# A change to a kernel

A Trainium2 kernel in raw Bass. Each change is traced through the code before it is run; then its result is given, and at the end why.

## The inputs

From the reference program:

~~~python
kernel_name = 'mk_sandwich_d1_jaxref_r8_91a45b'
~~~

The reference program's inputs, by name, type and shape:

~~~text
L0_attn_hidden_states: float32 [4, 512, 512]
L0_attn_q_codes: int32 [512, 4096]
L0_attn_q_scales: float32 [4, 4096]
L0_attn_k_codes: int32 [512, 1024]
L0_attn_k_scales: float32 [4, 1024]
L0_attn_v_codes: int32 [512, 1024]
L0_attn_v_scales: float32 [4, 1024]
L0_attn_o_codes: int32 [4096, 512]
L0_attn_o_scales: float32 [32, 512]
L0_ffn_gate_w: int32 [1376, 512]
L0_ffn_gate_s: float32 [1376]
L0_ffn_up_w: int32 [1376, 512]
L0_ffn_up_s: float32 [1376]
L0_ffn_down_w: int32 [512, 1376]
L0_ffn_down_s: float32 [512]
~~~

## The kernel

This version passes the check below. Parts that the changes do not touch are left out, as marked.

~~~python
import math
from contextlib import ExitStack
import concourse.bass as bass
from concourse import mybir
F32 = mybir.dt.float32
F16 = mybir.dt.float16
I32 = mybir.dt.int32
BF16 = mybir.dt.bfloat16
ALU = mybir.AluOpType
ACT = mybir.ActivationFunctionType
AX = mybir.AxisListType.X
P = 128
NB, S, D = 4, 512, 512
NH, NKV, HD = 32, 8, 128
GS = 128
HG = NH // NKV
KT = D // P
TT = S // P
NT = NB * TT
UNITS = NKV * NB
QW, KW = HG * HD, HD
GW = QW + 2 * KW
DFF = 1376
FT = -(-DFF // P)
FLAST = DFF - (FT - 1) * P
CHUNKS = GW // P
CROWS = NKV * CHUNKS
EXACT = 0
TINY = 1e-30
EPS = 1e-5
X_UP = 16.0
W_UP = 1024.0
P_UP = 4096.0
O_UP = 16.0
H_DOWN = 1.0 / 16.0
QK_UP = 16.0
SCORE_SCALE = float(HD) ** -0.5 / (QK_UP * QK_UP)
MASKED = 2.0 ** 30
NO_MINIMUM = 3.0e38
EXP_UP = math.log(P_UP)
GROUPS = ((3,), (2,), (1, 0))
ORDER = (3, 2, 1, 0)
NG = len(GROUPS)
DONE = (1, 2, 4)
S_AT = {3: (0, 0), 2: (1, 0), 1: (2, 0), 0: (2, 256)}
P_AT = {3: 0, 2: 512, 1: 896, 0: 1152}
PW = 1280
BLOCKS = PW // P
RING = 4
FULL = (("K", "Q0"), ("Q1",), ("Q2", "V"), ("Q3",))
LAST = (("Y0",), ("Y1",), ("Y2", "X0"), ("Y3", "X1"))
START = ("K", "Q0", "Q1", "Q2", "V", "Q3")
ROPED = tuple(piece for piece in START if piece != "V")
def slot_sequence(pieces):
    return ("O0", "O1", "O2") + pieces + ("O3",)
def sequence(slots):
    return tuple(x for pieces in slots for x in slot_sequence(pieces))
ENTRIES = len(sequence(FULL))
def place(slots, h, name):
    return sum(len(slot_sequence(p)) for p in slots[:h]) + slot_sequence(slots[h]).index(name)
def bank_of(U_parity, e):
    return (ENTRIES * U_parity + e) % RING
def pieces_before(U):
    return len(START) * (U + 1)
def outs_before(U):
    return HG * KT * U - 3 * KT
def made(U, r, h, slots):
    return [(U + 1, 1 - r, piece, bank_of(r, place(slots, h, piece)), pieces_before(U) + START.index(piece) + 1)
            for piece in slots[h] if piece[0] in "KVQ"]
def made_before(U, r, h, slots):
    return made(U, r, h - 1, slots) if h else made(U - 1, 1 - r, HG - 1, FULL)
def made_two_before(U, r, h, slots):
    return made(U, r, h - 2, slots) if h > 1 else made(U - 1, 1 - r, HG - 2 + h, FULL)
def rope_index(V, piece):
    return len(ROPED) * V + ROPED.index(piece)
ROPE_BUF = {"K": 0, "Q0": 1, "Q1": 2, "Q2": 0, "Q3": 2}
BUF_USERS = {buf: tuple(piece for piece in ROPED if ROPE_BUF[piece] == buf) for buf in range(3)}
def swaps_landed(V, piece):
    users = BUF_USERS[ROPE_BUF[piece]]
    return 32 * (len(users) * V + users.index(piece) + 1)
def buffer_before(V, piece):
    users = BUF_USERS[ROPE_BUF[piece]]
    at = users.index(piece)
    return rope_index(V, users[at - 1]) + 1 if at else rope_index(V - 1, users[-1]) + 1
def after(eng, sem, value):
    if isinstance(value, int) and value <= 0:
        return
    eng.wait_ge(sem, value)
def flat(ap):
    return ap.rearrange("p a w -> p (a w)")
def layer(nc, x, w_codes, w_scales, o_codes, o_scales,
# ... lines 92 to 94 left out
    with ctx:
        def sem(name):
            return ctx.enter_context(nc.semaphore(name))
        def psum(name, shape):
            return ctx.enter_context(nc.psum_tensor(name, shape, F32))
        def sb(name, shape, dt, where=ctx):
            return where.enter_context(nc.sbuf_tensor(name, shape, dt))
# ... lines 102 to 227 left out
        pt_lo_in = sem("pt_lo_in")
        oq_ps = sem("oq_ps")
        oq_hid = sem("oq_hid")
        oq_lod = sem("oq_lod")
        ot_in = sem("ot_in")
        o_ps = sem("o_ps")
        o_add = sem("o_add")
# ... lines 235 to 253 left out
        def rows_of(t):
            return y[:, t // TT, :, (t % TT) * P:(t % TT + 1) * P]
        def x_rows(t):
            return xs[:, t, :] if t < 2 * TT else y[:, t // TT, t % TT, :]
        def w_product(n):
            return prob[:, n % 2, 0:GW] if isinstance(n, int) and n < KT else w_scale[:, n % 2, :]
        block = ctx.enter_context(nc.Block())
        @block.sync
        def _(sp):
            def load_x(b):
                dst = xs[:, b * TT:(b + 1) * TT, :] if b < 2 else y[:, b, :, :]
                sp.dma_start(dst, x[b].rearrange("(t p) d -> p t d", p=P)).then_inc(x_in[b], 16)
            def load_code(n, buf):
                G, k = (n >> 2) & (NKV - 1), n & (KT - 1)
                sp.dma_start(w_code[:, buf, :],
                             w_codes[bass.ds(G, 1), bass.ds(k * P, P), :].rearrange("a p w -> p (a w)")
                             ).then_inc(w_in[buf], 16)
            def load_scale(n, buf):
                G, k = (n >> 2) & (NKV - 1), n & (KT - 1)
                sp.dma_start(w_scale[:, buf, :],
                             scratch[bass.ds(k, 1), bass.ds(G, 1), :].rearrange("k a w -> (k a) w").to_broadcast([P, GW])
                             ).then_inc(w_in[buf], 16)
            def load_w(n, buf):
                if n < KT + 2:
                    after(sp, w_prod, n - 1)
                else:
                    sp.wait_ge(w_lod, n - 1)
                sp.sem_inc(sp_passed)
                load_code(n, buf)
                load_scale(n, buf)
            def load_o(m):
                after(sp, o_cent, m)
                sp.sem_inc(sp_passed)
                H = m & (NH - 1)
                sp.dma_start(o_code[:, :], o_codes[bass.ds(H * P, P), :]).then_inc(o_in, 16)
            def swap_halves(V, vpar, piece):
                buf = ROPE_BUF[piece]
                after(sp, rot_sum, buffer_before(V, piece))
                sp.sem_inc(sp_passed)
                sp.wait_ge(other_done, rope_index(V, piece) + 1)
                sp.sem_inc(sp_passed)
                sp.dma_start(swap[0:64, buf, :], other[64:128, buf, :]).then_inc(swap_in[buf], 16)
                sp.dma_start(swap[64:128, buf, :], other[0:64, buf, :]).then_inc(swap_in[buf], 16)
            def turn_p_hi(n, hp):
                after(sp, oq_ps, n - 1)
                sp.sem_inc(sp_passed)
                sp.wait_ge(p_hid, n + 1)
                sp.sem_inc(sp_passed)
                sp.dma_start_transpose(pt_hi[:, hp, :, :], p_hi[:, :]).then_inc(pt_hi_in, 16)
            def turn_p_lo(n, hp):
                sp.wait_ge(p_lod, n + 1)
                sp.sem_inc(sp_passed)
                sp.dma_start_transpose(pt_lo[:, hp, :, :], p_lo[:, :]).then_inc(pt_lo_in, 16)
            def turn_o(n, hp):
                after(sp, o_ps, (n - 1) * KT)
                sp.sem_inc(sp_passed)
                sp.wait_ge(oq_lod, (n + 1) * TT)
                sp.sem_inc(sp_passed)
                sp.dma_start_transpose(ot[:, hp, :, :], flat(o_parts[:, :, :])).then_inc(ot_in, 16)
            sp.dma_start(scale_rows, w_scales.rearrange("k g (c j) -> (g c) k j", j=P)).then_inc(rows_in, 16)
            sp.dma_start(keep[:, :], keep_in).then_inc(rows_in, 16)
            for i in range(TT):
                sp.dma_start(xs[:, i, :], x[0, i * P:(i + 1) * P, :]).then_inc(x0_in[i], 16)
            load_code(0, 0)
            sp.wait_ge(rows_made, 1)
            sp.dma_start(scratch.rearrange("k g (c j) -> (g c) k j", j=P), scale_rows).then_inc(rows_out_dma, 16)
            sp.dma_start(ident[:, :], ident_in).then_inc(const_in, 16)
            load_code(1, 1)
            sp.dma_start(col_raw, head_scales).then_inc(cols_in, 16)
            sp.wait_ge(rows_out_dma, 16)
            load_scale(0, 0)
            load_scale(1, 1)
            load_w(2, 0)
            load_w(3, 1)
            for t, src in ((cos, cos_t), (sin, sin_t)):
                sp.dma_start(t[:, :], src).then_inc(table_in, 16)
            sp.wait_ge(mask_zero, 1)
            sp.dma_start(mask[:, S - P:], mask_in).then_inc(table_in, 16)
            load_x(1)
            load_w(4, 0)
            swap_halves(0, 0, "K")
            swap_halves(0, 0, "Q0")
            load_x(2)
            load_o(0)
            swap_halves(0, 0, "Q1")
            sp.dma_start(wo_scale[:, :, :], o_scales).then_inc(wo_in, 16)
            swap_halves(0, 0, "Q2")
            load_x(3)
            load_w(5, 1)
            for t, src in ((gate_f, gate_s), (up_f, up_s)):
                sp.dma_start(t[:, :], src).then_inc(sc_in, 16)
            def load_res(t):
                after(sp, m_res, t - 1)
                sp.dma_start(xres[:, t % 2, :], x[t // TT, (t % TT) * P:(t % TT + 1) * P, :]).then_inc(res_in[t % 2], 16)
            def unit(U, r, slots=FULL, first=False, more=True, last=False):
                for h in range(HG):
                    n = U * HG + h
                    if first and h == 0:
                        swap_halves(0, 0, "Q3")
                    else:
                        for V, vpar, piece, bank, taken in made_before(U, r, h, slots):
                            if piece != "V":
                                swap_halves(V, vpar, piece)
                    turn_p_hi(n, h % 2)
                    turn_p_lo(n, h % 2)
                    if not (first and h < 2):
                        turn_o(n - 2, h % 2)
                    if first:
                        load_o(h + 1)
                    elif h == 0 and not last:
                        load_o(U + HG)
                    if h == 3 and more:
                        load_w(U + 6, r)
                    if last:
                        if h == 0:
                            sp.wait_ge(rot_sum, len(ROPED) * UNITS)
                        load_res(h)
            unit(0, 0, first=True)
            unit(1, 1)
            for U in range(2, UNITS - 2):
                unit(U, U % 2)
            unit(UNITS - 2, 0, more=False)
            unit(UNITS - 1, 1, slots=LAST, more=False, last=True)
            turn_o(UNITS * HG - 2, 0)
            turn_o(UNITS * HG - 1, 1)
            sp.dma_start(down_f[:, :], down_s.rearrange("(a d) -> a d", a=1).to_broadcast([P, D])).then_inc(sc_in, 16)
            for c in range(NB):
                if c + 1 < NB:
                    for i in range(TT):
                        load_res((c + 1) * TT + i)
                for i in range(TT):
                    t = c * TT + i
                    sp.wait_ge(out_rdy, t + 1)
                    sp.dma_start(out[t // TT, (t % TT) * P:(t % TT + 1) * P, :], z[:, i, :]).then_inc(out_dma[i], 16)
            for i in range(TT):
                sp.wait_ge(out_dma[i], 16 * NB)
        @block.gpsimd
        def _(pool):
            pool.memset(mask[:, 0:S - P], 0.0).then_inc(mask_zero, 1)
            pool.memset(minus_half[:, :], -0.5).then_inc(half_set, 1)
            pool.wait_ge(half_set, 1)
            def rstd_batch(b):
                pool.wait_ge(ln_ve, b + 1)
                pool.tensor_tensor(rstd[:, :], ve[:, :], minus_half[:, :], ALU.pow).then_inc(ln_rstd, 1)
            def rope_add(V, vpar, piece, taken):
                buf = ROPE_BUF[piece]
                pool.wait_ge(piece_dve, taken)
                pool.sem_inc(pool_passed)
                pool.wait_ge(swap_in[buf], swaps_landed(V, piece))
                pool.sem_inc(pool_passed)
                pool.tensor_tensor(rot[:, buf, :], rot[:, buf, :], swap[:, buf, :], ALU.add).then_inc(rot_sum, 1)
            def rope_low(V, vpar, piece):
                buf = ROPE_BUF[piece]
                hi, lo = (k_hi[:, vpar, :], k_lo[:, vpar, :]) if piece == "K" else \
                    (q_hi[:, int(piece[1]), :], q_lo[:, int(piece[1]), :])
                pool.wait_ge(rot_hi, rope_index(V, piece) + 1)
                pool.sem_inc(pool_passed)
                pool.tensor_tensor(lo, rot[:, buf, :], hi, ALU.subtract).then_inc(rot_lo, 1)
            def p_low(n, hp):
                after(pool, pt_lo_in, 16 * n)
                pool.sem_inc(pool_passed)
                pool.wait_ge(p_hid, n + 1)
                pool.sem_inc(pool_passed)
                pool.tensor_tensor(p_lo[:, :], prob[:, hp, :], p_hi[:, :], ALU.subtract).then_inc(p_lod, 1)
            def dequant(n, buf):
                pool.wait_ge(w_in[buf], 32 * ((n >> 1) + 1))
                pool.sem_inc(pool_passed)
                centred = w_code[:, buf, :].bitcast(F32)
                pool.tensor_scalar(centred, w_code[:, buf, :], -8.0, W_UP, ALU.add, ALU.mult).then_inc(w_centred, 1)
                pool.wait_ge(w_centred, n - KT)
                pool.sem_inc(pool_passed)
                pool.tensor_tensor(w_product(n), centred, w_scale[:, buf, :], ALU.mult).then_inc(w_prod, 1)
            def start_rope(piece):
                rope_add(0, 0, piece, START.index(piece) + 1)
            rstd_batch(0)
            for b in range(2):
                pool.memset(y[:, b, :, :], 0.0).then_inc(y_zero, 1)
            rstd_batch(1)
            start_rope("K")
            rope_low(0, 0, "K")
            start_rope("Q0")
            rope_low(0, 0, "Q0")
            start_rope("Q1")
            rope_low(0, 0, "Q1")
            start_rope("Q2")
            rstd_batch(2)
            rope_low(0, 0, "Q2")
            def power(q):
                pool.wait_ge(m_ve, q + 1)
                pool.tensor_tensor(rstd[:, q % 4:q % 4 + 1], ve[:, q % 4:q % 4 + 1], minus_half[:, 0:1],
                                   ALU.pow).then_inc(m_rstd, 1)
            def unit(U, r, slots, last=False, first=False):
                for h in range(HG):
                    n = U * HG + h
                    p_low(n, h % 2)
                    if first and h < 2:
                        if h == 1:
                            rope_low(0, 0, "Q3")
                    else:
                        for V, vpar, piece, bank, taken in made_two_before(U, r, h, slots):
                            if piece != "V":
                                rope_low(V, vpar, piece)
                    if first and h == 0:
                        start_rope("Q3")
                        rstd_batch(3)
                    else:
                        for V, vpar, piece, bank, taken in made_before(U, r, h, slots):
                            if piece != "V":
                                rope_add(V, vpar, piece, taken)
                    if h == 1 and not last:
                        dequant(U + 5, 1 - r)
                    if U == 1 and h < 2:
                        pool.wait_ge(xt_ps, NT)
                        pool.memset(y[:, 2 + h, :, :], 0.0).then_inc(y_zero, 1)
                    if 2 <= U < 2 + 2 * KT:
                        dst, src = ((gate_w, gate_t), (up_w, up_t))[U % 2]
                        k, part = (U - 2) // 2, slice(h * DFF // HG, (h + 1) * DFF // HG)
                        pool.dma_start(dst[:, k, part], src[k * P:(k + 1) * P, part]).then_inc(ffn_in, 16)
                    if last and h:
                        power(2 * h - 1)
                    if last:
                        power(2 * h)
            unit(0, 0, FULL, first=True)
            unit(1, 1, FULL)
            pool.wait_ge(xt_lo, NT)
            for U in range(2, UNITS - 2):
                unit(U, U % 2, FULL)
            unit(UNITS - 2, 0, FULL)
            unit(UNITS - 1, 1, LAST, last=True)
            power(2 * TT - 1)
            full = (FT - 1) * P
            pool.wait_ge(oq_ps, UNITS * HG)
            pool.dma_start(down_w[:, 0:FT - 1, :], down_t[0:full, :].rearrange("(k p) f -> p k f", p=P)).then_inc(down_in, 16)
            pool.dma_start(down_w[0:FLAST, FT - 1, :], down_t[full:DFF, :]).then_inc(down_in, 16)
            for q in range(2 * TT, 3 * NT):
                power(q)
        @block.scalar
        def _(act):
            def w_high(n, up=1.0):
                act.wait_ge(w_prod, n + 1)
                act.activation(flat(w_hi[:, bass.ds(n & (2 * KT - 1), 1), :]), w_product(n), ACT.Copy,
                               scale=up).then_inc(w_hid, 1)
            def o_centre(m):
                act.wait_ge(o_in, 16 * (m + 1))
                act.activation(flat(wo[:, bass.ds(m & (2 * HG - 1), 1), :]), o_code[:, :], ACT.Copy,
                               bias=-8.0).then_inc(o_cent, 1)
            def x_high(t, bank):
                act.wait_ge(xt_ps, t + 1)
                act.activation(x_hi[:, :, t * P:(t + 1) * P], bank.rearrange("p (k c) -> p k c", k=KT),
                               ACT.Copy, scale=X_UP).then_inc(xt_hi, 1)
            def xt_high(b):
                for t in range(b * TT, (b + 1) * TT):
                    x_high(t, row_bank[t % 3])
            def rope_high(V, vpar, piece):
                buf = ROPE_BUF[piece]
                if piece == "K":
                    dst = k_hi[:, vpar, :]
                    after(act, s_ps, (V - 1) * HG * NG)
                else:
                    dst = q_hi[:, int(piece[1]), :]
                    after(act, s_ps, ((V - 1) * HG + int(piece[1]) + 1) * NG)
                act.wait_ge(rot_sum, rope_index(V, piece) + 1)
                act.activation(dst, rot[:, buf, :], ACT.Copy).then_inc(rot_hi, 1)
            def v_high(V, vpar, bank, taken):
                act.wait_ge(piece_ps, taken)
                after(act, oq_ps, (V - 1) * HG)
                act.activation(v_hi[:, vpar, :], ps_p[:, bank, :], ACT.Copy,
                               scale=O_UP / (X_UP * W_UP)).then_inc(v_hid, 1)
            def exps(n, hp, g):
                first, count = min(GROUPS[g]), len(GROUPS[g])
                act.wait_ge(low_done, n * TT + DONE[g])
                act.activation(exp_bias[:, hp, first:first + count], low[:, hp, first:first + count], ACT.Copy,
                               bias=EXP_UP).then_inc(bias_done, 1)
                act.wait_ge(bias_done, n * NG + g + 1)
                for i in GROUPS[g]:
                    a, w = P_AT[i], (i + 1) * P
                    act.activation(prob[:, hp, a:a + w], prob[:, hp, a:a + w], ACT.Exp,
                                   bias=exp_bias[:, hp, i:i + 1], scale=-1.0,
                                   accum_out=exp_sum[:, hp, i:i + 1]).then_inc(exp_done, 1)
            def p_high(n, hp):
                after(act, pt_hi_in, 16 * n)
                after(act, p_lod, n)
                act.wait_ge(exp_done, (n + 1) * TT)
                act.activation(p_hi[:, :], prob[:, hp, :], ACT.Copy).then_inc(p_hid, 1)
            def o_norm(n, h):
                act.wait_ge(oq_ps, n + 1)
                act.wait_ge(inv_done, n + 1)
                after(act, ot_in, 16 * n)
                for i in range(TT):
                    act.activation(o_hi[:, i * P:(i + 1) * P], ps_o[:, i * P:(i + 1) * P], ACT.Copy,
                                   scale=inv_sum[:, h, i:i + 1]).then_inc(oq_hid, 1)
            def rows_out(t, bank):
                act.wait_ge(y_ps, t + 1)
                act.activation(rows_of(t), bank.rearrange("p (k c) -> p k c", k=KT), ACT.Copy).then_inc(y_read, 1)
            def xn_high(t, bank):
                act.wait_ge(m_xt, t + 1)
                act.activation(x_hi[:, :, t * P:(t + 1) * P], bank.rearrange("p (k c) -> p k c", k=KT),
                               ACT.Copy, scale=X_UP).then_inc(m_xhi, 1)
            w_high(0, W_UP)
            xt_high(0)
            for n in range(1, KT):
                w_high(n, W_UP)
            xt_high(1)
            rope_high(0, 0, "K")
            act.wait_ge(table_in, 48)
            act.mul(mask[:, S - P:], mask[:, S - P:], -MASKED).then_inc(mask_set, 1)
            rope_high(0, 0, "Q0")
            rope_high(0, 0, "Q1")
            for g in range(NG):
                exps(0, 0, g)
            p_high(0, 0)
            v_high(0, 0, START.index("V") % 2, START.index("V") + 1)
            rope_high(0, 0, "Q2")
            o_centre(0)
            w_high(4, W_UP)
            act.wait_ge(wo_in, 16)
            act.mul(wo_scale[:, :, :], wo_scale[:, :, :], 1.0 / O_UP).then_inc(sc_cv, 1)
            def ffn_scales():
                act.wait_ge(sc_in, 32)
                act.mul(gate_f[:, :], gate_f[:, :], 1.0 / X_UP).then_inc(sc_cv, 1)
                act.mul(up_f[:, :], up_f[:, :], H_DOWN / X_UP).then_inc(sc_cv, 1)
            def unit(U, r, slots, last=False, first=False):
                for h in range(HG):
                    n = U * HG + h
                    if first and h:
                        o_centre(h)
                    if not (first and h < 2):
                        o_norm(n - 2, (h - 2) % HG)
                    if h == 3 and not last:
                        after(act, o_ps, outs_before(U) + 4)
                        o_centre(U + HG)
                    if h == 2 and not last:
                        act.wait_ge(piece_ps, pieces_before(U))
                        w_high(U + 5)
                    more = not (last and h == HG - 1)
                    late_rows = first and h < 2
                    def rows_high(i):
                        x_high((2 + h) * TT + i, ps_p[:, bank_of(0, place(FULL, h, f"O{i}")), :])
                    if more:
                        for g in range(NG):
                            exps(n + 1, (h + 1) % 2, g)
                        if late_rows:
                            for i in range(KT - 1):
                                rows_high(i)
                        p_high(n + 1, (h + 1) % 2)
                    if late_rows:
                        rows_high(3)
                    if first and h == 0:
                        rope_high(0, 0, "Q3")
                    else:
                        for V, vpar, piece, bank, taken in made_before(U, r, h, slots):
                            if piece != "V":
                                rope_high(V, vpar, piece)
                    for V, vpar, piece, bank, taken in made(U, r, h, slots):
                        if piece == "V":
                            v_high(V, vpar, bank, taken)
                    for piece in slots[h]:
                        if piece[0] in "XY":
                            (xn_high if piece[0] == "X" else rows_out)(
                                int(piece[1]), ps_p[:, bank_of(r, place(slots, h, piece)), :])
            unit(0, 0, FULL, first=True)
            unit(1, 1, FULL)
            for U in range(2, UNITS - 2):
                unit(U, U % 2, FULL)
            ffn_scales()
            unit(UNITS - 2, 0, FULL)
            unit(UNITS - 1, 1, LAST, last=True)
            o_norm(UNITS * HG - 2, HG - 2)
            o_norm(UNITS * HG - 1, HG - 1)
            xn_high(TT - 2, ps_p[:, 0, :])
            xn_high(TT - 1, ps_p[:, 1, :])
            act.wait_ge(sc_in, 48)
            act.mul(down_f[:, :], down_f[:, :], 1.0 / H_DOWN).then_inc(sc_cv, 1)
            act.wait_ge(sc_cv, 4)
            def hidden_high(c, f):
                j = c * FT + f
                rows = P if f < FT - 1 else FLAST
                act.wait_ge(hid_done, j + 1)
                after(act, d_ps, c * TT)
                act.activation(h_hi[0:rows, f, :], hid[0:rows, j % 2, :], ACT.Copy).then_inc(h_hid, 1)
            for c in range(NB):
                for f in range(FT):
                    j = c * FT + f
                    rows = P if f < FT - 1 else FLAST
                    if c + 1 < NB and f in (0, 2, 4, 6):
                        rows_out((c + 1) * TT + f // 2, turn_bank[0])
                    if c + 1 < NB and f in (4, 6, 8, 10):
                        xn_high((c + 1) * TT + (f - 4) // 2, turn_bank[1])
                    act.wait_ge(g_ps, j + 1)
                    after(act, hid_done, j - 1)
                    act.activation(silu[0:rows, j % 2, :], gu_bank[2 * (j % 2)][0:rows, :], ACT.Silu,
                                   scale=gate_f[0:rows, f:f + 1]).then_inc(silu_done, 1)
                    if f:
                        hidden_high(c, f - 1)
                hidden_high(c, FT - 1)
        @block.tensor
        def _(pe):
            pe.wait_ge(const_in, 16)
            def turn_x(t, bank):
                rows = x_rows(t)
                pe.wait_ge(ln_done, t + 1)
                for k in range(KT):
                    mm = pe.transpose(bank[:, k * P:(k + 1) * P], rows[:, k * P:(k + 1) * P], ident[:, :])
                mm.then_inc(xt_ps, 1)
            def xt(b):
                for t in range(b * TT, (b + 1) * TT):
                    after(pe, xt_lo, t - 2)
                    turn_x(t, row_bank[t % 3])
            def by_half(weights):
                return weights.rearrange("p (g k) w -> p g k w", g=2)
            def project(V, batch, piece, bank):
                a = QW if piece == "K" else int(piece[1]) * HD
                half = (V >> 2) & 1
                x0 = batch * S
                for k in range(KT):
                    if isinstance(V, int) and V == 0:
                        pe.wait_ge(w_hid if k == EXACT else w_lod, k + 1)
                    wh, wl = (flat(by_half(part)[:, bass.ds(half, 1), k, a:a + HD]) for part in (w_hi, w_lo))
                    xh, xl = x_hi[:, k, x0:x0 + S], x_lo[:, k, x0:x0 + S]
                    pe.matmul(ps_p[:, bank, :], wh, xh, start=(k == 0), stop=False)
                    mm = pe.matmul(ps_p[:, bank, :], wh, xl, start=False, stop=False)
                    if k != EXACT:
                        mm = pe.matmul(ps_p[:, bank, :], wl, xh, start=False, stop=(k == KT - 1))
                mm.then_inc(piece_ps, 1)
            def project_v(V, batch, bank):
                half = (V >> 2) & 1
                x0 = batch * S
                a = QW + KW
                for k in range(KT):
                    wh, wl = (flat(by_half(part)[:, bass.ds(half, 1), k, a:a + HD]) for part in (w_hi, w_lo))
                    for i in range(TT):
                        o = ps_p[:, bank, i * HD:(i + 1) * HD]
                        xh, xl = (part[:, k, x0 + i * P:x0 + (i + 1) * P] for part in (x_hi, x_lo))
                        pe.matmul(o, xh, wh, start=(k == 0 and i == 0), stop=False)
                        pe.matmul(o, xh, wl, start=False, stop=False)
                        mm = pe.matmul(o, xl, wh, start=False, stop=(k == KT - 1 and i == TT - 1))
                mm.then_inc(piece_ps, 1)
            def output(U, h, hp, nt, bank):
                w = flat(by_half(wo)[:, bass.ds((U >> 2) & 1, 1), h, nt * P:(nt + 1) * P])
                pe.matmul(ps_p[:, bank, :], w, flat(ot[:, hp, 0:TT, :]), start=True, stop=False)
                pe.matmul(ps_p[:, bank, :], w, flat(ot[:, hp, TT:2 * TT, :]), start=False, stop=True).then_inc(o_ps, 1)
# ... lines 695 to 707 left out
            def attend(n, upar, hp, v_taken):
# ... lines 709 to 712 left out
                for i in ORDER:
                    o = ps_o[:, i * P:(i + 1) * P]
                    for j in range(i + 1):
# ... lines 716 to 719 left out
                        mm = pe.matmul(o, pl, vh, start=False, stop=(i == ORDER[-1]))
                mm.then_inc(oq_ps, 1)
            def turn_y(t, bank):
                for k in range(KT):
                    mm = pe.transpose(bank[:, k * P:(k + 1) * P],
                                      y[:, t // TT, k, (t % TT) * P:(t % TT + 1) * P], ident[:, :])
                mm.then_inc(y_ps, 1)
            def turn_xn(t, bank):
                pe.wait_ge(m_xn, t + 1)
                for k in range(KT):
                    mm = pe.transpose(bank[:, k * P:(k + 1) * P], xn[:, t % 2, k * P:(k + 1) * P], ident[:, :])
                mm.then_inc(m_xt, 1)
            def start_piece(j):
                after(pe, piece_dve, j - 1)
                if j == 0:
                    pe.wait_ge(xt_lo, TT)
                (project_v(0, 0, j % 2) if START[j] == "V" else project(0, 0, START[j], j % 2))
# ... lines 737 to 745 left out
            start_piece(5)
            def unit(U, b, slots, last=False, first=False):
                r = b % 2
                names = sequence(slots)
                idle = place(slots, 3, "O0") if first else 0
                def bank_free(e):
                    if first and e < RING + idle:
# ... lines 753 to 755 left out
                        if back < 0:
                            pe.wait_ge(piece_dve, len(START))
                            pe.wait_ge(xt_lo, 2 * TT)
                        elif names[back][0] == "O":
                            pe.wait_ge(xt_lo, 2 * TT + sum(q[0] == "O" for q in names[:back + 1]))
                        else:
# ... lines 762 to 772 left out
                    if ahead[0] == "O":
                        after(pe, o_add, outs)
                    elif ahead[0] == "Y":
                        pe.wait_ge(y_read, int(ahead[1]) + 1)
                    elif ahead[0] == "X":
                        pe.wait_ge(m_xlo, int(ahead[1]) + 1)
                    else:
                        pe.wait_ge(piece_dve, pieces)
                def out_tile(n, h, nt):
                    e = place(slots, h, f"O{nt}")
                    if first and h < 2:
                        bank_free(e)
                        turn_x((2 + h) * TT + nt, ps_p[:, bank_of(r, e), :])
                        return
                    if first and h < 3:
                        return
                    bank_free(e)
                    if nt == 0:
                        pe.wait_ge(ot_in, 16 * (n - 2))
                    if h < 3:
                        output(U - 1, h + 1, (h + 1) % 2, nt, bank_of(r, e))
                    else:
                        if first:
                            pe.wait_ge(o_cent, 1)
                        elif b == 0 and nt == 0:
                            pe.wait_ge(o_cent, U + HG)
                        output(U, 0, 0, nt, bank_of(r, e))
                for h in range(HG):
                    n = U * HG + h
                    more = not (last and h == HG - 1)
                    nxt = (n + 1, U, r, h + 1) if h < HG - 1 else (n + 1, U + 1, (r + 1) % 2, 0)
                    if h > 1:
                        attend(n - 2, r, h % 2, pieces_before(U - 1) + START.index("V") + 1)
                    elif not first:
                        attend(n - 2, 1 - r, h % 2, pieces_before(U - 2) + START.index("V") + 1)
                    if more:
                        for g in range(NG):
                            scores(*nxt, g)
                    for nt in range(KT - 1):
                        out_tile(n, h, nt)
                    for piece in slots[h]:
                        e = place(slots, h, piece)
# ... lines 815 to 818 left out
                        if piece[0] == "Y":
                            turn_y(int(piece[1]), bank)
                        elif piece[0] == "X":
                            turn_xn(int(piece[1]), bank)
                        else:
# ... lines 824 to 827 left out
                            else:
                                project(U + 1, (b + 1) % NB, piece, bank_of(r, e))
                    out_tile(n, h, 3)
            unit(0, 0, FULL, first=True)
            unit(1, 1, FULL)
            for U in range(2, UNITS - 1):
                unit(U, U % NB, FULL)
            unit(UNITS - 1, NB - 1, LAST, last=True)
            outs = outs_before(UNITS) + 3 * KT
            def last_output(h, nt, bank):
                if nt == 0:
                    pe.wait_ge(ot_in, 16 * ((UNITS - 1) * HG + h + 1))
                output(UNITS - 1, h, h % 2, nt, bank)
            attend(UNITS * HG - 2, (UNITS - 1) % 2, 0, 0)
            pe.wait_ge(m_xlo, 2)
            pe.wait_ge(y_read, TT)
            pe.wait_ge(o_add, outs - 3 * KT)
            for nt in range(KT):
                last_output(1, nt, nt)
            attend(UNITS * HG - 1, (UNITS - 1) % 2, 1, 0)
            pe.wait_ge(o_add, outs - 3 * KT + 1)
            turn_xn(TT - 2, ps_p[:, 0, :])
# ... lines 850 to 856 left out
            def gate_up(c, f):
                j = c * FT + f
                rows = P if f < FT - 1 else FLAST
                after(pe, silu_done, j - 1)
                after(pe, hid_done, j - 1)
                for w, bank, done in ((gate_w, 2 * (j % 2), g_ps), (up_w, 2 * (j % 2) + 1, u_ps)):
                    o = gu_bank[bank][0:rows, :]
                    for k in range(KT):
                        wk = w[:, k, f * P:f * P + rows]
                        pe.matmul(o, wk, x_hi[:, k, c * S:(c + 1) * S], start=(k == 0), stop=False)
                        mm = pe.matmul(o, wk, x_lo[:, k, c * S:(c + 1) * S], start=False, stop=(k == KT - 1))
                    mm.then_inc(done, 1)
            pe.wait_ge(ffn_in, 2 * KT * HG * 16)
            gate_up(0, 0)
            for nt in range(KT):
                pe.wait_ge(o_add, outs - 2 * KT + nt + 1)
                last_output(3, nt, (nt + 2) % RING)
            pe.wait_ge(oq_lod, UNITS * HG * TT)
            for c in range(NB):
                for f in range(FT):
# ... lines 877 to 905 left out
        def _(dve):
            def w_low(n, up=1.0, exact=False):
                dve.wait_ge(w_hid, n + 1)
                at = bass.ds(n & (2 * KT - 1), 1)
                a = QW + KW if exact else 0
                dve.scalar_tensor_tensor(flat(w_lo[:, at, a:GW]), w_product(n)[:, a:GW], up, flat(w_hi[:, at, a:GW]),
                                         ALU.mult, ALU.subtract).then_inc(w_lod, 1)
# ... lines 913 to 928 left out
            def exact_factors():
                dve.wait_ge(cols_in, 16)
                dve.tensor_copy(col_round, col_raw).then_inc(factor_step, 1)
                dve.wait_ge(factor_step, 1)
                dve.tensor_scalar(col_sum, col_round, TINY, None, ALU.add).then_inc(factor_step, 1)
                dve.wait_ge(factor_step, 2)
                dve.reciprocal(col_inv, col_sum).then_inc(factor_step, 1)
                dve.wait_ge(factor_step, 3)
                dve.scalar_tensor_tensor(factor[:, :], col_raw, TINY, col_inv, ALU.add, ALU.mult).then_inc(factor_step, 1)
                dve.wait_ge(factor_step, 4)
            def dequant(n, buf):
                dve.wait_ge(w_in[buf], 32 * ((n >> 1) + 1))
                if isinstance(n, int) and n < KT:
                    after(dve, w_lod, n - 1)
                dve.sem_inc(dve_passed)
                dve.scalar_tensor_tensor(w_product(n), w_code[:, buf, :], -8.0, w_scale[:, buf, :],
                                         ALU.add, ALU.mult).then_inc(w_prod, 1)
            def norm_stats(b):
                for i in range(TT):
                    dve.wait_ge(x_in[b], 16) if b else dve.wait_ge(x0_in[i], 16)
                    dve.bn_stats(stats[:, i, :], x_rows(b * TT + i)).then_inc(ln_stat, 1)
                for i in range(TT):
                    dve.wait_ge(ln_stat, 2 * TT * b + TT)
                    dve.bn_aggr(mv[:, i, :], stats[:, i, :]).then_inc(ln_stat, 1)
                dve.wait_ge(ln_stat, 2 * TT * (b + 1))
                dve.tensor_scalar(ve[:, :], mv[:, :, 1], EPS, None, ALU.add).then_inc(ln_ve, 1)
            def norm_rows(b):
                dve.wait_ge(ln_rstd, b + 1)
                for i in range(TT):
                    t = b * TT + i
                    dve.tensor_scalar(x_rows(t), x_rows(t), mv[:, i, 0:1], rstd[:, i:i + 1],
                                      ALU.subtract, ALU.mult).then_inc(ln_done, 1)
            def x_low(t, bank):
                dve.wait_ge(xt_hi, t + 1)
                dve.scalar_tensor_tensor(x_lo[:, :, t * P:(t + 1) * P], bank.rearrange("p (k c) -> p k c", k=KT), X_UP,
                                         x_hi[:, :, t * P:(t + 1) * P], ALU.mult, ALU.subtract).then_inc(xt_lo, 1)
            def xt_low(b):
                for t in range(b * TT, (b + 1) * TT):
                    x_low(t, row_bank[t % 3])
            def take(V, vpar, piece, bank, taken):
# ... lines 969 to 973 left out
                else:
# ... lines 975 to 979 left out
                    G = (V >> 2) & (NKV - 1)
# ... lines 981 to 987 left out
            def start_piece(j):
                if j == 0:
                    dve.wait_ge(table_in, 48)
                take(0, 0, START[j], j % 2, j + 1)
            def add_output(U, b, h, nt, bank, n):
                dve.wait_ge(o_ps, n + 1)
                tile = y[:, b, nt, :]
                scale = wo_scale[:, bass.ds(((U >> 2) & (NKV - 1)) * HG + h, 1), nt]
                dve.scalar_tensor_tensor(tile, ps_p[:, bank, :], scale, tile, ALU.mult, ALU.add).then_inc(o_add, 1)
            def lows(n, hp, g):
                if g == 0:
                    after(dve, p_lod, n - 1)
                    dve.sem_inc(dve_passed)
                dve.wait_ge(s_ps, n * NG + g + 1)
                dve.sem_inc(dve_passed)
                for i in GROUPS[g]:
                    bank, col = S_AT[i]
                    w = (i + 1) * P
                    dve.tensor_tensor_reduce(prob[:, hp, P_AT[i]:P_AT[i] + w], ps_s[:, bank, col:col + w],
                                             mask[:, S - w:], -SCORE_SCALE, NO_MINIMUM, ALU.add, ALU.min,
                                             accum_out=low[:, hp, i:i + 1]).then_inc(low_done, 1)
            def o_low(n):
                h = n % HG
                dve.wait_ge(oq_hid, (n + 1) * TT)
                after(dve, ot_in, 16 * n)
                dve.sem_inc(dve_passed)
                for i in range(TT):
                    at = slice(i * P, (i + 1) * P)
                    dve.scalar_tensor_tensor(o_lo[:, at], ps_o[:, at], inv_sum[:, h, i:i + 1], o_hi[:, at],
                                             ALU.mult, ALU.subtract).then_inc(oq_lod, 1)
            def invert(n, h):
                dve.wait_ge(exp_done, (n + 1) * TT)
                dve.reciprocal(inv_sum[:, h, :], exp_sum[:, h % 2, :]).then_inc(inv_done, 1)
# ... lines 1021 to 1029 left out
            dequant(3, 1)
            w_low(2, W_UP)
            w_low(3, W_UP)
            exact_factors()
            norm_stats(1)
            start_piece(0)
            norm_rows(1)
            start_piece(1)
            xt_low(1)
            start_piece(2)
            start_piece(3)
            dve.wait_ge(mask_set, 1)
            for g in range(NG):
                lows(0, 0, g)
            norm_stats(2)
            start_piece(4)
            dequant(4, 0)
            norm_rows(2)
            w_low(4, W_UP, exact=True)
            start_piece(5)
            dve.wait_ge(y_zero, 2)
            dve.wait_ge(sc_cv, 1)
            step, asked = [0], [0]
            def link(ins):
                step[0] += 1
                ins.then_inc(m_step, 1)
                dve.wait_ge(m_step, step[0])
            def statistics(source):
                q = asked[0] % 4
                asked[0] += 1
                link(dve.bn_stats(stats[:, q, :], source))
                link(dve.bn_aggr(mv[:, q, :], stats[:, q, :]))
                dve.tensor_scalar(ve[:, q:q + 1], mv[:, q, 1:2], EPS, None, ALU.add).then_inc(m_ve, 1)
            def newest():
                dve.wait_ge(m_rstd, asked[0])
                return (asked[0] - 1) % 4
            def rows_first(t):
                dve.wait_ge(y_read, t + 1)
                statistics(rows_of(t))
            def rows_add(t):
                q = newest()
                link(dve.tensor_scalar(rows_of(t), rows_of(t), mv[:, q, 0:1], rstd[:, q:q + 1],
                                       ALU.subtract, ALU.mult))
                dve.wait_ge(res_in[t % 2], 16 * (t // 2 + 1))
                dve.tensor_tensor(rows_of(t), rows_of(t), xres[:, t % 2, :].rearrange("p (k c) -> p k c", k=KT),
                                  ALU.add).then_inc(m_res, 1)
                dve.wait_ge(m_res, t + 1)
                statistics(rows_of(t))
            def to_xn(t):
                q = newest()
                if t == 0:
                    dve.wait_ge(rot_lo, len(ROPED) * UNITS)
                after(dve, m_xt, t - 1)
                dve.tensor_scalar(xn[:, t % 2, :].rearrange("p (k c) -> p k c", k=KT), rows_of(t), mv[:, q, 0:1],
                                  rstd[:, q:q + 1], ALU.subtract, ALU.mult).then_inc(m_xn, 1)
            def xn_low(t, bank):
                dve.wait_ge(m_xhi, t + 1)
                dve.scalar_tensor_tensor(x_lo[:, :, t * P:(t + 1) * P], bank.rearrange("p (k c) -> p k c", k=KT), X_UP,
                                         x_hi[:, :, t * P:(t + 1) * P], ALU.mult, ALU.subtract).then_inc(m_xlo, 1)
            def add_last(h, nt, bank):
                add_output(UNITS - 1, NB - 1, h, nt, bank, outs_before(UNITS) + (h - 1) * KT + nt)
            def unit(U, b, slots, last=False, first=False):
                r = b % 2
                def out_tile(h, nt):
                    bank = bank_of(r, place(slots, h, f"O{nt}"))
                    before = outs_before(U) + h * KT + nt
                    if h > 2:
                        add_output(U, b, 0, nt, bank, before)
                    elif first and h < 2:
                        x_low((2 + h) * TT + nt, ps_p[:, bank, :])
                    elif not first:
                        add_output(U - 1, (b - 1) % NB, h + 1, nt, bank, before)
                for h in range(HG):
                    n = U * HG + h
                    hp = (h + 1) % 2
                    more = not (last and h == HG - 1)
                    if U == 2 and h == 3:
                        dve.wait_ge(y_zero, NB)
                    if more:
                        for g in range(NG):
                            lows(n + 1, hp, g)
                    if n > 1:
                        o_low(n - 2)
                    for nt in range(KT - 1):
                        out_tile(h, nt)
                    invert(n, h)
                    if first and h == 0:
                        norm_stats(3)
                    if last and h:
                        rows_add(h - 1)
                    for piece in slots[h]:
                        if piece[0] == "X":
                            xn_low(int(piece[1]), ps_p[:, bank_of(r, place(slots, h, piece)), :])
                    for V, vpar, piece, bank, taken in made(U, r, h, slots):
                        if piece != "V":
                            take(V, vpar, piece, bank, taken)
                        if first and piece == "K":
                            norm_rows(3)
                    out_tile(h, 3)
                    for V, vpar, piece, bank, taken in made(U, r, h, slots):
                        if piece == "V":
                            take(V, vpar, piece, bank, taken)
                    if h == 3 and not last:
                        w_low(U + 5, exact=(b + 5) % KT == EXACT)
                    if last and h:
                        to_xn(h - 1)
                    if last:
                        rows_first(h)
            unit(0, 0, FULL, first=True)
            unit(1, 1, FULL)
            for U in range(2, UNITS - 1):
                unit(U, U % NB, FULL)
            unit(UNITS - 1, NB - 1, LAST, last=True)
            def hidden_low(c, f):
                j = c * FT + f
                rows = P if f < FT - 1 else FLAST
                dve.wait_ge(h_hid, j + 1)
                dve.tensor_tensor(h_lo[0:rows, f, :], hid[0:rows, j % 2, :], h_hi[0:rows, f, :],
                                  ALU.subtract).then_inc(h_lod, 1)
            o_low(UNITS * HG - 2)
            rows_add(TT - 1)
            for nt in range(KT):
                add_last(1, nt, nt)
            o_low(UNITS * HG - 1)
            to_xn(TT - 1)
            xn_low(TT - 2, ps_p[:, 0, :])
            xn_low(TT - 1, ps_p[:, 1, :])
            for h in (2, 3):
                for nt in range(KT):
                    add_last(h, nt, (nt + 2) % RING)
            dve.wait_ge(sc_cv, 4)
            def finish(t):
                i = t % TT
                q = newest()
                link(dve.tensor_scalar(z[:, i, :], z[:, i, :], mv[:, q, 0:1], rstd[:, q:q + 1],
                                       ALU.subtract, ALU.mult))
                zi = z[:, i, :].rearrange("p (k c) -> p k c", k=KT)
                dve.tensor_tensor(zi, zi, rows_of(t), ALU.add).then_inc(out_rdy, 1)
            for c in range(NB):
                for f in range(FT):
                    j = c * FT + f
                    rows = P if f < FT - 1 else FLAST
                    if c + 1 < NB and f in (4, 6, 8, 10):
                        xn_low((c + 1) * TT + (f - 4) // 2, turn_bank[1])
                    dve.wait_ge(silu_done, j + 1)
                    dve.wait_ge(u_ps, j + 1)
                    after(dve, h_lod, j - 1)
                    dve.scalar_tensor_tensor(hid[0:rows, j % 2, :], gu_bank[2 * (j % 2) + 1][0:rows, :],
                                             up_f[0:rows, f:f + 1], silu[0:rows, j % 2, :],
                                             ALU.mult, ALU.mult).then_inc(hid_done, 1)
                    if f:
                        hidden_low(c, f - 1)
                    if c + 1 < NB:
                        t = (c + 1) * TT + f // 2
                        if f in (2, 4, 6, 8):
                            to_xn(t - 1)
                        if f in (0, 2, 4, 6):
                            rows_first(t)
                        if f in (1, 3, 5, 7):
                            rows_add(t)
                hidden_low(c, FT - 1)
                for i in range(TT):
                    t = c * TT + i
                    dve.wait_ge(d_ps, t + 1)
                    after(dve, out_dma[i], 16 * c)
# ... lines 1195 to 1198 left out
def rope_tables():
    import numpy as np
    f32 = np.float32
    inv = f32(1.0) / f32(10000.0) ** (np.arange(0, HD, 2, dtype=f32) / f32(HD))
    angle = np.arange(S, dtype=f32)[:, None] * inv[None, :]
    up = f32(QK_UP / (X_UP * W_UP))
    cos, sin = np.cos(angle).T * up, np.sin(angle).T * up
    return np.concatenate([cos, cos]).astype(f32), np.concatenate([sin, -sin]).astype(f32)
def halves(a):
    import numpy as np
    r, c = a.shape
    return np.ascontiguousarray(a.reshape(r, c // HD, HD // 2, 2).transpose(0, 1, 3, 2).reshape(r, c))
def by_group(*arrays):
    import numpy as np
    return np.concatenate([a.reshape(a.shape[0], NKV, -1).transpose(1, 0, 2) for a in arrays], axis=2)
def by_head(a):
    return a.reshape(-1, HD).T
def by_partition(scales):
    import numpy as np
    return np.pad(scales, (0, FT * P - DFF)).reshape(FT, P).T
def kernel(**inputs):
# ... lines 1220 to 1224 left out
    arrays = {
# ... lines 1226 to 1236 left out
        "keep_in": np.tile((np.arange(CHUNKS) < (QW + KW) // P).astype(np.float32), NKV)[:, None],
# ... lines 1238 to 1240 left out
    args = [nc.dram_tensor(k, v.shape, mybir.dt.from_np(v.dtype), kind="ExternalInput").ap() for k, v in arrays.items()]
    out = nc.dram_tensor("out", (NB, S, D), F32, kind="ExternalOutput").ap()
    scratch = nc.dram_tensor("scratch", (KT, NKV, GW), F32, kind="Internal").ap()
# ... lines 1244 to 1246 left out
~~~

## The check

Each version is built for the chip and then run in the instruction-level simulator with its race detector on. The run must end, and the outputs must be finite and agree with the reference within bounds. A version can fail by a data race, a semaphore race, a deadlock, NaN or inf, wrong values, a read of memory that it has not written, or a refusal by the build. The simulator fills memory that was never written with NaN and refuses most reads of bytes that still belong to an earlier tile.

## Change 1, to the kernel above

~~~diff
--- before.py
+++ after.py
@@ -354,12 +354,14 @@
                         for V, vpar, piece, bank, taken in made_before(U, r, h, slots):
                             if piece != "V":
                                 swap_halves(V, vpar, piece)
+                    if first and h:
+                        load_o(h)
                     turn_p_hi(n, h % 2)
                     turn_p_lo(n, h % 2)
                     if not (first and h < 2):
                         turn_o(n - 2, h % 2)
-                    if first:
-                        load_o(h + 1)
+                    if first and h == 3:
+                        load_o(HG)
                     elif h == 0 and not last:
                         load_o(U + HG)
                     if h == 3 and more:
@@ -575,8 +577,6 @@
             def unit(U, r, slots, last=False, first=False):
                 for h in range(HG):
                     n = U * HG + h
-                    if first and h:
-                        o_centre(h)
                     if not (first and h < 2):
                         o_norm(n - 2, (h - 2) % HG)
                     if h == 3 and not last:
@@ -607,6 +607,8 @@
                     for V, vpar, piece, bank, taken in made(U, r, h, slots):
                         if piece == "V":
                             v_high(V, vpar, bank, taken)
+                    if first and h:
+                        o_centre(h)
                     for piece in slots[h]:
                         if piece[0] in "XY":
                             (xn_high if piece[0] == "X" else rows_out)(
@@ -1108,9 +1110,11 @@
                     if more:
                         for g in range(NG):
                             lows(n + 1, hp, g)
+                    if h == 0:
+                        out_tile(h, 0)
                     if n > 1:
                         o_low(n - 2)
-                    for nt in range(KT - 1):
+                    for nt in range(0 if h else 1, KT - 1):
                         out_tile(h, nt)
                     invert(n, h)
                     if first and h == 0:
~~~

### Trace

1. The hunks in order.
 - SP `unit`, added `if first and h: load_o(h)` before `turn_p_hi`: `o_code`, `o_in`, wait on `o_cent`.
 - SP `unit`, `if first: load_o(h + 1)` becomes `if first and h == 3: load_o(HG)`, with `elif h == 0 and not last: load_o(U + HG)` kept below it: same buffer and semaphores.
 - ACT `unit`, `if first and h: o_centre(h)` moves from the head of the slot to after the `v_high` loop: `wo`, `o_code`, `o_in`, `o_cent`.
 - DVE `unit`, `out_tile(0, 0)` moves ahead of `o_low(n - 2)` for h = 0, and the later loop starts at 1 there: `y` or `x_lo`, `ps_p`, `o_add` or `xt_lo`, against `oq_lod`.

2. SP order of `load_o`, before the change. Startup issues `load_o(0)`. In unit 0, `if first` takes every h: `load_o(1)`, `(2)`, `(3)`, `(4)`. Unit 1 h=0 issues `load_o(5)`. The sequence is 0 to 5, in step with `after(sp, o_cent, m)`.

3. SP order after the change. At unit 0 h=0, `if first and h` is false, so there is no load at the head. `turn_p_hi(0, 0)` and `turn_p_lo(0, 0)` follow, and `turn_o` is skipped. Then `first and h == 3` is false. Does the `elif` now fire? The call is `unit(0, 0, first=True)`, so `last` is False and h is 0; the branch is true and issues `load_o(0 + 4)`. The old `if first:` had shielded that branch. The sequence becomes 0, then 4, and only later 1, 2, 3, 4.

4. What `load_o(4)` waits for. `after(sp, o_cent, m)` with m = 4 is an integer above zero, so SP executes `wait_ge(o_cent, 4)`. The increments of `o_cent` come from ACT's `o_centre(m)`, one each. Before unit 0, ACT runs `o_centre(0)`, behind `o_in` >= 16, which `load_o(0)` supplies. So `o_cent` reaches 1.

5. Can ACT bring it to 4? The next is `o_centre(1)` in unit 0 h=1, which begins `act.wait_ge(o_in, 16 * 2)`. The printed `o_in` increments are only those of `load_o`; one has been issued, giving 16. `load_o(1)` stands at SP unit 0 h=1, behind the blocked wait. Thus `o_cent` stays at 1 and `o_in` at 16. SP needs ACT and ACT needs SP. The cycle has no timing in it.

6. Does ACT get even that far? In unit 0 h=1 it runs `exps(2, ...)` and `p_high(2, 0)`, whose `after(act, pt_hi_in, 32)` needs `turn_p_hi(1)`. That transpose is also behind SP's blocked wait, so ACT already stops at `p_high(2, 0)`, earlier than `o_centre(1)`. Either wait holds the cycle closed.

7. The moved `o_centre`. Each `o_centre(h)` in unit 0 keeps its own `wait_ge(o_in, 16 * (h + 1))`, and writes `wo` slot h. For h=1 the new place is after `p_high(2)`. PE's first read of `wo` slots beyond 0 would be `output(0, 1, ...)` in unit 1, and slot 0 is guarded by `pe.wait_ge(o_cent, 1)`. None of this is reached past step 6, so it cannot fail ahead of the hang.

8. The DVE move. In unit 0 h=0, n = 0, so `o_low` is skipped; the order is `lows(1)`, `x_low(8)`, `x_low(9)`, `x_low(10)`, the same as before. In unit 1 h=0, n = 4, `add_output(0, 0, 1, 0, bank, before)` would go ahead of `o_low(2)`, waiting `o_ps` >= `outs_before(1)` + 1 = 5. PE's output there waits `ot_in` >= 32, that is `turn_o(0)` and `turn_o(1)`, which need `oq_lod` for n = 0 and 1 only, not 2. So this reorder does not form a cycle of its own. `bank_free` and `attend` are partly left out, but unit 1 is not reached.

9. Could an access race before the stop? Up to `load_o(4)` every stream is the same as before the change: the SP prefix through `turn_p_lo(0, 0)`, ACT through its unit 0 h=0, and DVE through unit 0 h=0. The second `o_code` write is never issued, since its wait precedes the `dma_start`. No clobber of `o_code` follows.

10. Weighing. The one fault is certain on any schedule: SP waits for `o_cent` >= 4 while only `o_centre(0)` can complete, because loads 1 to 3 come after that wait in the same SP stream. No new unordered access is issued before it. The forecast is a deadlock in unit 0, with SP at `load_o(4)` and the other engines stopping behind the missing transposes.

Verdict before the run: it deadlocks (chance of passing: 2 in 100).

### Result

The version deadlocked.

~~~text
DeadlockException: Deadlock detected!
simulate(): machine quiescent with 41 timeline(s) still parked — deadlock:
  core 0 I-130: parked on SemWait { wait: SyncWait { sync_type: semaphore, id: 148, ant_name: Some("o_cent"), wait_mode: sem_ge_imm, wait_value: Some(4), wait_reg: None }, receive_overhead_ns: 0 }
  core 0 I-22553: parked on SemWait { wait: SyncWait { sync_type: semaphore, id: 142, ant_name: Some("xt_hi"), wait_mode: sem_ge_imm, wait_value: Some(16), wait_reg: None }, receive_overhead_ns: 7 }
  core 0 I-3072: parked on SemWait { wait: SyncWait { sync_type: semaphore, id: 153, ant_name: Some("swap_in0"), wait_mode: sem_ge_imm, wait_value: Some(96), wait_reg: None }, receive_overhead_ns: 8 }
  core 0 I-5368: parked on SemWait { wait: SyncWait { sync_type: semaphore, id: 166, ant_name: Some("pt_hi_in"), wait_mode: sem_ge_imm, wait_value: Some(32), wait_reg: None }, receive_overhead_ns: 4 }
  core 0 I-9814: parked on SemWait { wait: SyncWait { sync_type: semaphore, id: 143, ant_name: Some("xt_lo"), wait_mode: sem_ge_imm, wait_value: Some(16), wait_reg: None }, receive_overhead_ns: 29 }
[cut]
~~~

## Trying a fix

Steps 3 to 5 found it: I-130's wait for o_cent >= 4 is load_o(4) through the exposed elif. Excluding first there is insufficient: ACT's head-of-slot o_centre(4) now precedes moved o_centre(3), whereas load_o(4) needs o_cent 4. It must follow. The message is cut.

~~~diff
--- before.py
+++ after.py
@@ -363,5 +363,5 @@
                     if first and h == 3:
                         load_o(HG)
-                    elif h == 0 and not last:
+                    elif h == 0 and not (first or last):
                         load_o(U + HG)
                     if h == 3 and more:
@@ -580,5 +580,5 @@
                     if not (first and h < 2):
                         o_norm(n - 2, (h - 2) % HG)
-                    if h == 3 and not last:
+                    if h == 3 and not (first or last):
                         after(act, o_ps, outs_before(U) + 4)
                         o_centre(U + HG)
@@ -610,4 +610,6 @@
                     if first and h:
                         o_centre(h)
+                    if first and h == 3:
+                        o_centre(HG)
                     for piece in slots[h]:
                         if piece[0] in "XY":
~~~

Loads and centrings now both run 0, 1, 2, 3, 4, 5, so each o_code reuse has a reachable o_cent wait. load_o(3) needs only o_centre(2), and o_centre(4) follows o_centre(3). The first reads of wo slots 1 to 3 remain ordered through ot_in and SP's o_cent waits. The remaining risk is a left-out ps_o or bank guard that relied on o_low preceding the moved DVE out_tile. Chance of passing: 88 in 100.

The patched version passed the check.

The pass confirms that loads and centrings in one numeric order leave no cycle in the simulator; the patched version was not run on a chip. No run tested any of the three hunks alone, so the need for the two ACT hunks rests on the code. The patch cures the fault. It keeps every move of the change, and gives up only the early place of `o_centre(4)` in ACT's unit 0. The reordered `out_tile` also passes.

## Why change 1 failed

The rule comes from the code: a wait whose increments, here made by ACT, depend on work that stands behind it in the same stream never ends. In the starting kernel `if first:` took every h and shielded the branch, and `o_centre(3)` at the head of its slot kept the centrings in number order. A chip would hang too; the Trainium skill lists unsatisfiable semaphore waits as a hang's cause.

The trace in hindsight. The forecast was right, by the right cause. Step 3 decided it by testing whether the `elif` fires at h = 0; steps 4 and 5 closed the cycle, and those three hold. Step 6 named ACT's stop, which the message prints. Step 10's close is wrong for one engine: Pool stopped at `swap_in0` 96, behind a swap DMA that SP never issued, not behind a missing transpose. Step 7 is incomplete: it checked each moved `o_centre(h)` alone and missed `o_centre(4)`, which in the trip h = 3 now stands ahead of `o_centre(3)`, a second cycle that no run showed alone. The first result leaves step 8's reordering of `out_tile` before `o_low` unreached; the patched version keeps it and passes. Step 8 leaned on `attend` and `bank_free`, partly left out, and said so.

To carry over. When an `if` that guards an `elif` is narrowed, list which trips now fall through and write out the full sequence of numbered calls. When a numbered consumer moves within a loop body, check that its calls still run in the order that their waits need, against every other call of it, those in the same trip included.
